# A change to a kernel

A Trainium2 kernel in Tile. Each change is traced through the code before it is run; then its result is given, and at the end why.

## The inputs

From the reference program:

~~~python
kernel_name = 'mk_conv_attn_hybrid_d2_conv_nchw256_1e4387'
~~~

The reference program's inputs, by name, type and shape:

~~~text
x: float32 [4, 256, 64, 64]
L0_conv_w_off: float32 [27, 256, 3, 3]
L0_conv_b_off: float32 [27]
L0_conv_w_conv: float32 [256, 256, 3, 3]
L1_attn_gamma: float32 [256]
L1_attn_beta: float32 [256]
L1_attn_Wq: float32 [256, 256]
L1_attn_Wk: float32 [256, 256]
L1_attn_Wv: float32 [256, 256]
L1_attn_Wg: float32 [256, 256]
L1_attn_bg: float32 [256]
L1_attn_Wo: float32 [256, 256]
L1_attn_bo: float32 [256]
L1_ffn_router_w: float32 [8, 256]
L1_ffn_w1: float32 [8, 256, 256]
L1_ffn_b1: float32 [8, 256]
L1_ffn_w2: float32 [8, 256, 256]
L1_ffn_b2: float32 [8, 256]
~~~

## The kernel

This version passes the check below. Parts that the changes do not touch are left out, as marked.

~~~python
import math
from contextlib import ExitStack
import concourse.bass as bass
import concourse.tile as tile
from concourse import mybir
from concourse.masks import make_identity
from concourse._compat import with_exitstack
F32 = mybir.dt.float32
I32 = mybir.dt.int32
AF = mybir.ActivationFunctionType
ALU = mybir.AluOpType
AX = mybir.AxisListType
PSUM = bass.MemoryType.PSUM
DRAM = bass.MemoryType.DRAM
P = 128
B, C, H, W = 4, 256, 64, 64
HW = H * W
NCH = C // P
K2 = 9
NR = HW // P
NOFF = 3 * K2
QUAD = 32
# ... lines 23 to 29 stand in the diff
STEPS = NR * K2
NGB = 10
AHEAD = NGB + 1
LOAD_AHEAD = 6
FIRST = 32
EARLY = 3
PERIOD = 22
NBLK = HW // BLK
GROUP = 8
EPS = 1e-5
HALVES = 2
HB = NBLK // HALVES
TOK = B * HB * BLK
# ... lines 43 to 50 left out
NG = B * NT
ROW = C + 4
ATT_SCALE = 1.0 / math.sqrt(DHEAD) / math.sqrt(HW)
@with_exitstack
def conv_attn_moe_kernel(
# ... lines 56 to 70 left out
    router_w: bass.AP,
# ... lines 72 to 75 left out
    out: bass.AP,
):
    nc = tc.nc
    V, S, T, G = nc.vector, nc.scalar, nc.tensor, nc.gpsimd
    const = ctx.enter_context(tc.tile_pool(name="const", bufs=1))
    dram = ctx.enter_context(tc.tile_pool(name="dram", bufs=1, space=DRAM))
    ident = const.tile([P, P], F32, name="ident")
# ... lines 83 to 89 stand in the diff
        mv = m.rearrange("p (g s) -> p g s", s=size)
        G.memset(m, value)
        G.affine_select(
            out=mv, in_=mv, compare_op=ALU.is_ge, fill=0.0, base=0,
            pattern=[[-size, P // size], [0, size]], channel_multiplier=1,
        )
        G.affine_select(
            out=mv, in_=mv, compare_op=ALU.is_ge, fill=0.0, base=size - 1,
            pattern=[[size, P // size], [0, size]], channel_multiplier=-1,
        )
        return m
    def per_channel(ap, name):
        t = const.tile([P, NCH], F32, name=name)
        with nc.allow_non_contiguous_dma(reason="a small vector, one element per partition"):
            nc.sync.dma_start(t, ap.rearrange("(ch p) -> p ch", p=P))
        return t
    def load_weight(pool, ap, name):
# ... lines 107 to 114 stand in the diff
                T.transpose(tp[:, ch * P : (ch + 1) * P], w[:, ch * P : (ch + 1) * P], ident)
            wT = pool.tile([P, C], F32, name=f"{name}_wT{n}", tag="sT")
            S.copy(wT, tp)
            for ch in range(NCH):
                T.matmul(
                    pr[:, n, :], wT[:, ch * P : (ch + 1) * P], rw[:, ch, :],
                    start=(ch == 0), stop=(ch == NCH - 1),
                )
# ... lines 123 to 144 stand in the diff
        st = pool.tile([P, NT, V.BN_STATS_DIM], F32, name=f"{name}_st", tag="ln_st")
        mv = pool.tile([P, NT, V.BN_AGGR_DIM], F32, name=f"{name}_mv", tag="ln_mv")
        for i in range(NT):
            V.bn_stats(st[:, i, :], src[:, i, :])
            V.bn_aggr(mv[:, i, :], st[:, i, :])
        r = rstd_of(pool, mv[:, :, 1], NT, name, twice)
        for i in range(NT):
            V.tensor_scalar(
                dst[:, i, :], src[:, i, :], mv[:, i, 0:1], r[:, i : i + 1],
                ALU.subtract, ALU.mult,
            )
    tables = [dram.tile([TH * TW, 2 * C], F32, name=f"table{b}") for b in range(B)]
    t1 = [
        [dram.tile([P, NT, CR], F32, name=f"t1_{b}_{j}") for j in range(NBLK)]
        for b in range(B)
    ]
    with ExitStack() as actx:
        aw = actx.enter_context(tc.tile_pool(name="a_w", bufs=1))
# ... lines 163 to 165 left out
        atmp = actx.enter_context(tc.tile_pool(name="a_tmp", bufs=1))
        ag = actx.enter_context(tc.tile_pool(name="a_gather", bufs=1))
        asm = actx.enter_context(tc.tile_pool(name="a_sm", bufs=5))
        ast = actx.enter_context(tc.tile_pool(name="a_stage", bufs=2))
        ps_tp = actx.enter_context(tc.tile_pool(name="ps_tp", bufs=4, space=PSUM))
        ps_om = actx.enter_context(tc.tile_pool(name="ps_om", bufs=2, space=PSUM))
        ps_acc = actx.enter_context(tc.tile_pool(name="ps_acc", bufs=2, space=PSUM))
        group_mean = block_diagonal(aw, "group_mean", GROUP, 1.0 / GROUP)
        xraw = {}
        def load_image(b):
            t = ax.tile([P, NCH, HW], F32, name=f"xraw{b}", tag="xraw")
            for ch in range(NCH):
                for h in range(2):
                    cols = slice(h * HW // 2, (h + 1) * HW // 2)
# ... lines 180 to 185 left out
        woff_sb = aw.tile([P, NCH, 3, 3, QUAD], F32, name="woff_sb")
        V.memset(woff_sb, 0.0)
        for ch in range(NCH):
# ... lines 189 to 192 left out
        boff_sb = aw.tile([3 * QUAD, 1], F32, name="boff_sb")
        V.memset(boff_sb, 0.0)
        nc.sync.dma_start(boff_sb[QUAD : QUAD + NOFF], b_off.unsqueeze(1))
        tap_sum = aw.tile([3 * QUAD, NOFF], F32, name="tap_sum")
        for kj in range(3):
            ps = slice(kj * QUAD, (kj + 1) * QUAD)
            V.tensor_copy(tap_sum[ps], ident[ps, kj * QUAD : kj * QUAD + NOFF])
        ocs = [aw.tile([3 * QUAD, RB, W], F32, name=f"oc{n}") for n in range(3)]
        for oc in ocs:
            V.memset(oc, 0.0)
# ... lines 203 to 209 stand in the diff
            tv = tables[b].rearrange("(y x) (two c) -> y x two c", x=TW, two=2)
            zv = zeros.rearrange("p (a two c) -> p a two c", a=1, two=2)
            nc.sync.dma_start(tv[0, 1 : W + 1, 0, :], zeros[:W, :C])
            nc.sync.dma_start(tv[H, 1 : W + 1, 1, :], zeros[:W, :C])
            nc.sync.dma_start(tv[H + 1], zv[:TW, 0])
            nc.sync.dma_start(tv[: H + 1, 0], zv[: H + 1, 0])
            nc.sync.dma_start(
                tv[: H + 1, W + 1 :], zv[: H + 1].to_broadcast([H + 1, 2, 2, C])
            )
        grid = aw.tile([P, 2, NR, K2], F32, name="grid")
        taps = aw.tile([P, 2, NR, K2], F32, name="taps")
        gi = atmp.tile([P, 2, NR, K2], I32, name="gi", tag="ki32")
        for half in range(2):
            ps = slice(half * 64, half * 64 + 64)
            G.iota(gi[ps, 0], pattern=[[2, NR], [0, K2]], base=half - 1, channel_multiplier=0)
            G.iota(gi[ps, 1], pattern=[[0, NR], [0, K2]], base=-1, channel_multiplier=1)
        V.tensor_copy(grid, gi)
        ti = atmp.tile([P, 2, NR, K2], I32, name="ti", tag="ki32")
        G.iota(ti[:, 0], pattern=[[0, NR], [1, 3], [0, 3]], base=0, channel_multiplier=0)
        G.iota(ti[:, 1], pattern=[[0, NR], [0, 3], [1, 3]], base=0, channel_multiplier=0)
        V.tensor_copy(taps, ti)
        params, stores = {}, {}
        def pieces(b):
            first, later = [], []
            xr = xraw[b]
            st = asm.tile([P, NCH, NBLK, V.BN_STATS_DIM], F32, name=f"gst{b}", tag="gst", bufs=1)
            mv = asm.tile([P, NCH, V.BN_AGGR_DIM], F32, name=f"gmv{b}", tag="gmv", bufs=2)
            gm = asm.tile([P, NCH], F32, name=f"gm{b}", tag="gm", bufs=2)
            dv = asm.tile([P, NCH], F32, name=f"dv{b}", tag="dv", bufs=2)
            nb = asm.tile([P, NCH], F32, name=f"nb{b}", tag="nb", bufs=2)
# ... lines 240 to 242 left out
            def stats(ch, j):
                V.bn_stats(st[:, ch, j, :], xr[:, ch, j * BLK : (j + 1) * BLK])
                if j == NBLK - 1:
                    V.bn_aggr(mv[:, ch, :], st[:, ch].rearrange("p j s -> p (j s)"))
            def group_of(src):
                pm.append(ps_om.tile([P, NCH], F32, name=f"pm{b}_{len(pm)}", tag="om"))
                T.matmul(pm[-1], group_mean, src, start=True, stop=True)
            def deviations():
                V.tensor_copy(gm, pm[0])
                V.tensor_tensor(dv, mv[:, :, 0], gm, ALU.subtract)
                V.tensor_tensor(dv, dv, dv, ALU.mult)
                V.tensor_tensor(dv, dv, mv[:, :, 1], ALU.add)
            def shift():
                V.scalar_tensor_tensor(nb, gm, -1.0, rs, ALU.mult, ALU.mult)
            n = FIRST
            out_ = later if b else first
            for ch in range(NCH):
                for j in range(NBLK):
                    out_.append((n, lambda ch=ch, j=j: stats(ch, j)))
                    n += 1
            out_.append((n + 1, lambda: group_of(mv[:, :, 0])))
            out_.append((n + 2, deviations))
            out_.append((n + 3, lambda: group_of(dv)))
            out_.append((n + 4, lambda: V.tensor_scalar(ve, pm[1], EPS, None, ALU.add)))
            out_.append(
                (n + 5, lambda: G.tensor_tensor(rs, ve, nhalf[:, :NCH], ALU.pow))
            )
            out_.append((n + 7, shift))
# ... lines 271 to 273 left out
            om = atmp.tile([P, NR, NOFF], F32, name=f"om{b}", tag="om") if b else None
            def block(q, at, table=True, offsets=True, alone=False):
# ... lines 276 to 280 left out
                def norm(ch):
                    if ch == 0:
# ... lines 283 to 286 left out
                        if lo > y0:
                            G.memset(t["xs"][:, :, 0, :], 0.0)
                        if hi < y0 + RB + 2:
                            G.memset(t["xs"][:, :, RB + 1, :], 0.0)
                    to, of = t["xs"][:, ch, lo - y0 : hi - y0], xrv[:, ch, lo:hi]
                    scale, bias = rs[:, ch : ch + 1], nb[:, ch : ch + 1]
                    if alone:
                        V.tensor_scalar(to, of, scale, bias, ALU.mult, ALU.add)
                    else:
                        S.activation(to, of, AF.Identity, bias=bias, scale=scale)
# ... lines 297 to 304 left out
                def leave(i):
# ... lines 306 to 308 left out
                    S.copy(zt[:, i, :], t["tp"])
# ... lines 310 to 320 left out
                def rows_of(n):
                    if n == 0:
                        t["po"] = ps_om.tile([3 * QUAD, RB, W], F32, name=f"po{b}_{q}", tag="om")
# ... lines 324 to 330 left out
                def shifted(kj):
                    ps = slice(kj * QUAD, (kj + 1) * QUAD)
                    to = slice(max(0, 1 - kj), W - max(0, kj - 1))
                    of = slice(max(0, kj - 1), W - max(0, 1 - kj))
                    S.activation(
                        oc[ps, :, to], t["po"][ps, :, of], AF.Identity, bias=boff_sb[ps]
                    )
                def summed(half):
                    if half == 0:
                        t["pt"] = ps_om.tile([P, NT, NOFF], F32, name=f"pt{b}_{q}", tag="om")
                    ocf = oc.rearrange("p y x -> p (y x)")
                    for i in range(half * 2, half * 2 + 2):
# ... lines 343 to 346 left out
                def kept():
                    of[q] = om[:, rows_in(q), :] if b else atmp.tile(
                        [P, NT, NOFF], F32, name=f"om{b}_{q}", tag="om_", bufs=2
# ... lines 350 to 369 left out
            def positions(rows, given, at, each):
# ... lines 371 to 382 left out
                def placed():
                    V.tensor_tensor(
                        tmp("pos", "pos"),
                        given()[:, :, : 2 * K2].rearrange("p r (k two) -> p two r k", two=2),
                        grid[:, :, rows], ALU.add,
                    )
# ... lines 389 to 401 left out
                def add(a, c):
# ... lines 403 to 409 left out
                def other():
# ... lines 411 to 452 left out
            for q in range(EARLY, NBLK):
                at = (q - 2) * NT * K2 + 12
# ... lines 455 to 463 left out
        ss, tps, sTs, accs, outs, last_corner = {}, {}, {}, {}, {}, {}
# ... lines 465 to 479 left out
        def corner0(n):
            b, r, k = split(n)
            ss[n] = asm.tile([P, C], F32, name=f"s{n}", tag="s")
# ... lines 483 to 486 left out
        def corner(n, c):
            if 0 <= n < B * STEPS:
                b, r, k = split(n)
                last_corner[n] = V.scalar_tensor_tensor(
                    ss[n], gs[n % NGB][:, c * C : (c + 1) * C],
                    params[b][1][:, c, r, k : k + 1], ss[n], ALU.mult, ALU.add,
# ... lines 493 to 497 left out
        def turned(n):
            s = ss.pop(n)
# ... lines 500 to 504 left out
        def to_sbuf(n):
            sTs[n] = asm.tile([P, C], F32, name=f"sT{n}", tag="sT")
            S.copy(sTs[n], tps.pop(n))
        def product(n):
            b, r, k = split(n)
            if k == 0:
                accs[n // K2] = ps_acc.tile([P, BLK], F32, name=f"acc{b}_{r}", tag="acc")
# ... lines 512 to 517 left out
                for ch in range(NCH):
                    T.matmul(
                        accs[n // K2][:, C:CR], xraw[b][:, ch, r * P : (r + 1) * P],
                        rwc_sb[:, ch, :], start=False, stop=False,
                    )
            sT = sTs.pop(n)
            for ch in range(NCH):
                T.matmul(
                    accs[n // K2][:, :CR], sT[:, ch * P : (ch + 1) * P], wconv_sb[:, ch, k, :],
                    start=False, stop=(k == K2 - 1 and ch == NCH - 1),
                )
        def done(tile_):
            b, r = divmod(tile_, NR)
            if r % NT == 0:
                outs[b] = ast.tile([P, NT, CR], F32, name=f"o{b}_{r}", tag="o")
            S.copy(outs[b][:, r % NT, :], accs.pop(tile_)[:, :CR])
            if r % NT == NT - 1:
                nc.sync.dma_start(t1[b][r // NT], outs[b])
        borders(0)
        todo = {}
        for when, fn in pieces(0):
            todo.setdefault(when, []).append(fn)
        routed(
            [wconv_sb[:, ch, k, :] for k in range(K2) for ch in range(NCH)], rwc_sb, ps_tp, ps_om,
# ... lines 542 to 544 left out
        with tc.manual_schedule(engines=order):
# ... lines 546 to 552 left out
            for n in range(total + 2):
                b, at = divmod(n + LOAD_AHEAD, STEPS)
                if at == 0 or n == 0:
                    if b + 1 < B:
# ... lines 557 to 559 left out
                        for when, fn in pieces(b + 1):
                            todo.setdefault(b * STEPS + when, []).append(fn)
# ... lines 562 to 572 left out
                for fn in todo.pop(n, ()):
                    fn()
                if n % 2 == 0 and n + NGB < total:
                    g = gather(n + NGB)
                    tc.add_manual_dep(
# ... lines 578 to 581 left out
                        reason="the next gather's buffer",
# ... lines 583 to 585 left out
    STATE = BLK * C // P
    early_state = state_pool.tile([P, HB * B * STATE], F32, name="early_state")
    state = [
        [
            early_state[:, (j * B + b) * STATE : (j * B + b + 1) * STATE] if j < HB
            else state_pool.tile([P, STATE], F32, name=f"st{b}_{j}")
# ... lines 592 to 595 left out
    t2 = {
        (b, j): dram.tile([P, NT, C], F32, name=f"t2_{b}_{j}")
        for b in range(B) for j in range(HB)
# ... lines 599 to 601 left out
    def token_major(b, j):
        return state[b][j].rearrange("p (t c) -> p t c", c=C)
    def transpose_in(psum_pool, src, name):
        for ch in range(NCH):
            tp = psum_pool.tile([P, BLK], F32, name=f"{name}_{ch}", tag="tp")
# ... lines 607 to 613 left out
    def project(psum_pool, w, src, ch, name):
        ps = psum_pool.tile([P, BLK], F32, name=name, tag="mm")
        for ci in range(NCH):
            T.matmul(
                ps, w[:, ci, ch * P : (ch + 1) * P], src[:, ci, :],
                start=(ci == 0), stop=(ci == NCH - 1),
            )
        return ps
    route_pool = ctx.enter_context(tc.tile_pool(name="route", bufs=1))
    wctx = ctx.enter_context(ExitStack())
# ... lines 624 to 630 stand in the diff
    nc.sync.dma_start(bo_sb[:, :C], bo.partition_broadcast(P))
    bo_c = per_channel(bo, "bo_c")
    rsum = route_pool.tile([P, NE], F32, name="rsum")
    gamma_c = per_channel(gamma, "gamma_c")
    beta_c = per_channel(beta, "beta_c")
    bg_c = per_channel(bg, "bg_c")
    with ExitStack() as bctx:
        bw = bctx.enter_context(tc.tile_pool(name="b_w", bufs=1))
        bt = bctx.enter_context(tc.tile_pool(name="b_t", bufs=3))
        bs = bctx.enter_context(tc.tile_pool(name="b_s", bufs=2))
        bqk = bctx.enter_context(tc.tile_pool(name="b_qk", bufs=2 * B + 3))
        ps_tp = bctx.enter_context(tc.tile_pool(name="ps_tpb", bufs=3, space=PSUM))
        ps_mm = bctx.enter_context(tc.tile_pool(name="ps_mmb", bufs=4, space=PSUM))
        wq_sb = load_weight(bw, wq, "wq_sb")
        wk_sb = load_weight(bw, wk, "wk_sb")
        with ExitStack() as ectx:
            et = ectx.enter_context(tc.tile_pool(name="e_t", bufs=1))
            ps_e = ectx.enter_context(tc.tile_pool(name="ps_e", bufs=1, space=PSUM))
# ... lines 649 to 655 stand in the diff
                        pb[:, n, :], alike[:, ch, :] if n == 0 else ones, rw_sb[:, ch, :],
# ... lines 657 to 672 stand in the diff
                        mn[:, ch, :], tp, AF.Identity,
                        scale=gamma_c[:, ch : ch + 1], bias=beta_c[:, ch : ch + 1],
                    )
                q = bqk.tile([P, NCH, BLK], F32, name=f"q{b}_{j}", tag="qk")
                k = bqk.tile([P, NCH, BLK], F32, name=f"k{b}_{j}", tag="qk")
                for w, dst, n in ((wq_sb, q, "q"), (wk_sb, k, "k")):
                    for ch in range(NCH):
                        S.copy(dst[:, ch, :], project(ps_mm, w, mn, ch, f"p{n}{b}_{j}_{ch}"))
                qs.append(q)
                ks.append(k)
            for s_ in range(B):
                for t_ in range(B):
                    for ch in range(NCH):
                        junk = bs.tile([P, BLK], F32, name=f"junk{s_}{t_}{ch}_{j}", tag="junk")
                        V.scalar_tensor_tensor(
                            junk, qs[s_][:, ch, :], 1.0, ks[t_][:, ch, :],
# ... lines 689 to 694 stand in the diff
        T.matmul(pl, head_sum, per_ch.rearrange("p ch n -> p (ch n)"), start=True, stop=True)
        rows = NCH * B
        lg = bw.tile([P, rows, B], F32, name="lg")
        V.tensor_scalar(lg, pl.rearrange("p (r t) -> p r t", t=B), ATT_SCALE, None, ALU.mult)
        mx = bw.tile([P, rows], F32, name="mx")
        V.tensor_reduce(mx, lg, AX.X, ALU.max)
        V.tensor_tensor(
            lg, lg, mx.unsqueeze(2).to_broadcast([P, rows, B]), ALU.subtract
        )
        S.activation(lg, lg, AF.Exp)
        V.tensor_reduce(mx, lg, AX.X, ALU.add)
        V.reciprocal(mx, mx)
        V.tensor_tensor(
            att.rearrange("p ch s t -> p (ch s) t"), lg,
            mx.unsqueeze(2).to_broadcast([P, rows, B]), ALU.mult,
        )
    xs_rows = [dram.tile([NE * CAP + TB, ROW], F32, name=f"xs_rows{g}") for g in range(HALVES)]
    ys_rows = [dram.tile([2 * TOK, C], F32, name=f"ys_rows{g}") for g in range(HALVES)]
    gates = route_pool.tile([P, NBLK, 2, NG], F32, name="gates")
    rank_i = route_pool.tile([P, NE], I32, name="rank_i")
    G.iota(rank_i, pattern=[[-1, NE]], base=NE, channel_multiplier=0)
# ... lines 716 to 718 left out
    G.iota(base0_i, pattern=[[CAP, NE]], base=0, channel_multiplier=0)
# ... lines 720 to 722 left out
    G.memset(earlier, 1.0)
    G.affine_select(
# ... lines 725 to 729 left out
    same_expert = route_pool.tile([P, NE, NG], F32, name="same_expert")
    G.memset(same_expert, 1.0)
    G.memset(same_expert[:, :, 0:1], 0.0)
    place_i = route_pool.tile([P, NT], I32, name="place_i")
    G.iota(place_i, pattern=[[1, NT]], base=0, channel_multiplier=NT)
    place = route_pool.tile([P, NT, ROW - C], F32, name="place")
    G.memset(place, 0.0)
    V.tensor_copy(place[:, :, 0], place_i)
    plan_pool = ctx.enter_context(tc.tile_pool(name="plan", bufs=1, side="right"))
    no_row = plan_pool.tile([P, ROW], F32, name="no_row")
    G.memset(no_row, 0.0)
    G.memset(no_row[:, C : C + 1], float(TOK))
    def over_experts(ap):
        return ap.unsqueeze(2).to_broadcast([P, NG, NE])
    def over_tiles(ap):
        return ap.unsqueeze(1).to_broadcast([P, NG, NE])
    def first_max(pool, lg, name, which):
        m = pool.tile([P, NG], F32, name=f"m{which}_{name}", tag=f"top_m{which}")
        V.tensor_reduce(m, lg, AX.X, ALU.max)
        oh = pool.tile([P, NG, NE], F32, name=f"oh{which}_{name}", tag=f"top_oh{which}", bufs=1)
        V.tensor_tensor(oh, lg, over_experts(m), ALU.is_equal)
        V.tensor_tensor(oh, oh, over_tiles(rank), ALU.mult)
        mr = pool.tile([P, NG], F32, name=f"mr{which}_{name}", tag=f"top_mr{which}")
# ... lines 753 to 755 left out
    bu = ctx.enter_context(tc.tile_pool(name="d_u", bufs=B + 2, side="right"))
    bs = ctx.enter_context(tc.tile_pool(name="d_s", bufs=2, side="right"))
    ps_s = ctx.enter_context(tc.tile_pool(name="ps_sd", bufs=1, space=PSUM))
    with ExitStack() as bctx:
        bt = bctx.enter_context(tc.tile_pool(name="d_t", bufs=2))
        ps_mm = bctx.enter_context(tc.tile_pool(name="ps_mmd", bufs=3, space=PSUM))
        ps_o = bctx.enter_context(tc.tile_pool(name="ps_od", bufs=2, space=PSUM))
        ts, gs, os_, pvs, pos_, lns, us, ss, bases = {}, {}, {}, {}, {}, {}, {}, {}, {}
        def value(j, t_, ch):
            if t_ == 0 and ch == 0:
                for s_ in range(B):
                    os_[j, s_] = bt.tile(
                        [P, NCH, BLK], F32, name=f"mix{s_}_{j}", tag="o", bufs=B
                    )
            pv = pvs[j, t_, ch] = project(
                ps_mm, wv_sb, channel_major(t_, j), ch, f"pv{t_}_{j}_{ch}"
            )
            if t_ == 0:
                for s_ in range(B):
                    S.activation(
                        os_[j, s_][:, ch, :], pv, AF.Copy, scale=att[:, ch, s_, 0:1]
                    )
        def mixed(j, t_, ch, images=range(B)):
            for s_ in images:
                o, a = os_[j, s_][:, ch, :], att[:, ch, s_, t_ : t_ + 1]
                V.scalar_tensor_tensor(o, pvs[j, t_, ch], a, o, ALU.mult, ALU.add)
        def gate(j, b):
            g = gs[j, b] = bt.tile([P, NCH, BLK], F32, name=f"gate{b}_{j}", tag="g")
            for ch in range(NCH):
                S.activation(
                    g[:, ch, :],
                    project(ps_mm, wg_sb, channel_major(b, j), ch, f"pg{b}_{j}_{ch}"),
                    AF.Sigmoid, bias=bg_c[:, ch : ch + 1],
                )
        def residual(j, b):
            for i in range(0, NT, 2):
                t = ts[j, b, i] = bt.tile(
# ... lines 793 to 799 stand in the diff
                V.tensor_tensor(o[:, ch, :], o[:, ch, :], g[:, ch, :], ALU.mult)
        def output(j, b):
            o = os_.pop((j, b))
            for i in range(0, NT, 2):
                po = ps_o.tile([P, 2, BLK], F32, name=f"po{b}_{j}_{i}", tag="po")
                pos_[j, b, i] = po
                for n in range(2):
                    for ch in range(NCH):
                        T.matmul(
                            po[:, n, :CR], o[:, ch, (i + n) * P : (i + n + 1) * P],
                            wo_sb[:, ch, :], start=(ch == 0), stop=(ch == NCH - 1),
                        )
# ... lines 812 to 818 stand in the diff
            for i in range(0, NT, 2):
                po, t = pos_.pop((j, b, i)), ts.pop((j, b, i))
                V.tensor_tensor(r[:, i : i + 2, :], po[:, :, :C], t[:, :, :C], ALU.add)
                n = b * NT + i
                V.tensor_tensor(
                    ss[j][:, n : n + 2, :], po[:, :, C:CR], t[:, :, C:], ALU.add
# ... lines 825 to 855 stand in the diff
                    u[:, i, :C], x_[:, i, :], AF.Identity,
                    bias=nb[:, n : n + 1], scale=r[:, n : n + 1],
# ... lines 858 to 865 stand in the diff
            V.tensor_tensor(lg, lg, mean, ALU.add)
            m1, oh1, mr1 = first_max(bs, lg, f"{j}", 1)
            V.scalar_tensor_tensor(lg, oh1, -3.0e38, lg, ALU.mult, ALU.add)
            m2, oh2, _ = first_max(bs, lg, f"{j}", 2)
            dl = bs.tile([P, NG], F32, name=f"dl{j}", tag="dl")
            V.tensor_tensor(dl, m1, m2, ALU.subtract)
            S.activation(gates[:, j, 0], dl, AF.Sigmoid)
            S.activation(gates[:, j, 1], dl, AF.Sigmoid, scale=-1.0)
            for b in range(B):
                S.copy(us[j, b][:, :, C + 1], mr1[:, b * NT : (b + 1) * NT])
            c = bs.tile([P, NE, NG], F32, name=f"c{j}", tag="c", bufs=1)
            V.tensor_tensor(c.rearrange("p e n -> p n e"), oh1, oh2, ALU.add)
            upto = bs.tile([P, NE, NG], F32, name=f"upto{j}", tag="upto", bufs=1)
            V.tensor_tensor_scan(
                upto.rearrange("p e n -> p (e n)"),
                same_expert.rearrange("p e n -> p (e n)"),
                c.rearrange("p e n -> p (e n)"), 0.0, ALU.mult, ALU.add,
            )
            picked[j] = c, upto, oh1, oh2
        def count(j):
            c, upto, oh1, oh2 = picked[j]
            pp = ps_s.tile([P, NE * NG + NE], F32, name=f"pp{j}", tag="small")
            of_tiles = pp[:, : NE * NG]
            T.matmul(of_tiles, ones, upto.rearrange("p e n -> p (e n)"), start=True, stop=False)
            T.matmul(
                of_tiles, not_earlier, c.rearrange("p e n -> p (e n)"), start=False, stop=True
            )
            T.matmul(pp[:, NE * NG :], ones, upto[:, :, NG - 1], start=True, stop=True)
            picked[j] = pp, oh1, oh2
        waiting = []
        scattered = []
        def placed(j):
            pp, oh1, oh2 = picked.pop(j)
            base = bases[j - 1] if j % HB else base0
            pos = bs.tile([P, NG, NE], F32, name=f"pos{j}", tag="lg", bufs=1)
            V.tensor_tensor(
                pos, pp[:, : NE * NG].rearrange("p (e n) -> p n e", n=NG), over_tiles(base),
                ALU.add,
            )
            after = bs.tile([P, NE], F32, name=f"base{j}", tag="base")
            V.tensor_tensor(after, pp[:, NE * NG :], base, ALU.add)
            bases[j] = after
            slots = bs.tile([P, 2, NG], I32, name=f"slots{j}", tag="slots")
            for k, oh in enumerate((oh1, oh2)):
                V.tensor_tensor(oh, oh, pos, ALU.mult)
                row = bs.tile([P, NG], F32, name=f"row{j}_{k}", tag="row")
                V.tensor_reduce(row, oh, AX.X, ALU.add)
                V.tensor_copy(slots[:, k], row)
            waiting.extend(
                (us[j, n // NT], slots, n, k, xs_rows[j // HB])
                for n in range(NG) for k in range(2)
            )
        def scatter(most):
            for _ in range(min(most, len(waiting))):
                u, slots, n, k, rows_ = waiting.pop(0)
                s = G.indirect_dma_start(
                    out=rows_,
                    out_offset=bass.IndirectOffsetOnAxis(ap=slots[:, k, n : n + 1], axis=0),
                    in_=u[:, n % NT, :], in_offset=None,
                )
                in_turn(s, issued[-1:])
                scattered.append(s)
                tc.declare_no_dep(s.ins, group="scatter", reason="disjoint rows")
                tc.add_to_no_dep_group("scatter", s.ins)
        def block(j):
            last = j > 0
# ... lines 932 to 959 stand in the diff
                mixed(j, 3, 1, [b])
                gated(j, b)
            output(j, 0)
            gate(j, 2)
            for ch in range(NCH):
# ... lines 965 to 993 stand in the diff
            base = bases[(g + 1) * HB - 1]
            ends = plan_pool.tile([P, NE], I32, name=f"ends{g}")
            V.tensor_copy(ends, base)
            nt = bs.tile([P, NE], I32, name=f"nt{g}", tag="nt", bufs=1)
            V.tensor_tensor(base, base, base0, ALU.subtract)
            V.tensor_scalar(base, base, float(TB - 1), None, ALU.add)
            V.tensor_copy(nt, base)
            V.tensor_single_scalar(nt, nt, TB.bit_length() - 1, ALU.arith_shift_right)
            ntf = bs.tile([P, NE], F32, name=f"ntf{g}", tag="ntf", bufs=1)
            V.tensor_copy(ntf, nt)
            yield
            cum = bs.tile([P, NE], F32, name=f"cum{g}", tag="cum", bufs=1)
            V.tensor_copy(cum[:, 0:1], ntf[:, 0:1])
            for e in range(1, NE):
                V.tensor_tensor(
                    cum[:, e : e + 1], cum[:, e - 1 : e], ntf[:, e : e + 1], ALU.add
                )
            yield
            past = bs.tile([P, NTILE, NE], F32, name=f"past{g}", tag="past", bufs=1)
            V.tensor_tensor(
                past, tile_f.unsqueeze(2).to_broadcast([P, NTILE, NE]),
                cum.unsqueeze(1).to_broadcast([P, NTILE, NE]), ALU.is_ge,
            )
            ef = bs.tile([P, NTILE], F32, name=f"ef{g}", tag="ef", bufs=1)
            V.tensor_reduce(ef, past, AX.X, ALU.add)
            yield
            V.tensor_tensor(
                past, past, ntf.unsqueeze(1).to_broadcast([P, NTILE, NE]), ALU.mult
            )
            off = bs.tile([P, NTILE], F32, name=f"off{g}", tag="off", bufs=1)
            V.tensor_reduce(off, past, AX.X, ALU.add)
            yield
            V.tensor_tensor(off, tile_f, off, ALU.subtract)
            V.tensor_scalar(off, off, float(TB), None, ALU.mult)
            V.scalar_tensor_tensor(off, ef, float(CAP), off, ALU.mult, ALU.add)
            V.tensor_scalar(off, off, float(NE * CAP), None, ALU.min)
            V.tensor_scalar(ef, ef, float(NE - 1), None, ALU.min)
# ... lines 1031 to 1036 left out
            V.tensor_scalar(tile_rank, ef, -1.0, float(NE), ALU.mult, ALU.add)
            plans[g] = ends, tile_row, tile_e, tile_rank
        def fill(g):
            for e in range(-1, NE):
# ... lines 1041 to 1045 left out
                s = nc.sync.dma_start(
                    xs_rows[g][bass.ds(end, TB)].rearrange("(p t) c -> p t c", p=P),
                    no_row.unsqueeze(1).to_broadcast([P, NTB, ROW]),
                )
                tc.declare_no_dep(s.ins, group="scatter", reason="disjoint rows")
                tc.add_to_no_dep_group("scatter", s.ins)
                yield
        tile_i = bs.tile([P, NTILE], I32, name="tile_i", tag="ef", bufs=1)
        G.iota(tile_i, pattern=[[1, NTILE]], base=0, channel_multiplier=0)
# ... lines 1055 to 1057 left out
        def experts_in():
            b1_sb = bs.tile([P, NCH, NE], F32, name="b1_sb", tag="b1", bufs=1)
            nc.sync.dma_start(b1_sb, b1.rearrange("(ch p) e -> p ch e", p=P))
            for e in range(NE):
                for w, at in ((w1, 0), (w2, W1ROW)):
                    nc.sync.dma_start(
                        experts[:, e, at : at + NCH * C].rearrange(
# ... lines 1065 to 1076 left out
        for j in range(NBLK):
            block(j)
            if j == HB:
# ... lines 1080 to 1083 left out
            if j == HB + 1:
# ... lines 1085 to 1094 left out
    def fetch(n):
        g, q = tiles[n]
        row = nc.sync.value_load(plans[g][1][0:1, q : q + 1], min_val=0, max_val=NE * CAP)
        xts[n] = mt.tile([P, NTB, ROW], F32, name=f"xt{n}", tag="xt", bufs=XTS)
# ... lines 1099 to 1101 left out
    def weights1(n):
        g, q = tiles[n]
        which[n] = S.value_load(plans[g][2][0:1, q : q + 1], min_val=0, max_val=NE - 1)
        w1s[n] = mw.tile([P, W1ROW], F32, name=f"w1_{n}", tag="w1")
        S.copy(
            w1s[n], experts[:, bass.ds(which[n], 1), :W1ROW].rearrange("p e w -> p (e w)")
        )
    def weights2(n):
        w2s[n] = mw.tile([P, WROW - W1ROW], F32, name=f"w2_{n}", tag="w2")
        S.copy(
            w2s[n],
            experts[:, bass.ds(which.pop(n), 1), W1ROW:].rearrange("p e w -> p (e w)"),
        )
    def turned_in(n):
# ... lines 1116 to 1118 left out
        for ch in range(NCH):
# ... lines 1120 to 1126 left out
        V.tensor_scalar(
            second, xt[:, :, C + 1], plans[g][3][:, q : q + 1], float(TOK),
            ALU.not_equal, ALU.mult,
        )
        places[n] = mt.tile([P, NTB], I32, name=f"to{n}", tag="to", bufs=8)
        V.tensor_tensor(places[n], second, xt[:, :, C], ALU.add)
    def hidden(n):
        w, xT = w1s.pop(n), xTs.pop(n)
        w1_sb = w[:, : NCH * C].rearrange("p (ch o) -> p ch o", ch=NCH)
        hTs[n] = mt.tile([P, NCH, TB], F32, name=f"hT{n}", tag="hT")
        for f in range(NCH):
# ... lines 1138 to 1143 left out
            S.activation(
                hTs[n][:, f, :], ph, AF.Gelu,
                bias=w[:, NCH * C + f : NCH * C + f + 1],
            )
    def result(n):
        g, q = tiles[n]
        w, hT, xt = w2s.pop(n), hTs.pop(n), xts.pop(n)
        w2_sb = w[:, : NCH * C].rearrange("p (ch o) -> p ch o", ch=NCH)
        py = ps_y.tile([P, NTB, C], F32, name=f"py{n}", tag="y")
# ... lines 1153 to 1159 left out
        V.tensor_tensor(
            y, py, w[:, NCH * C :].unsqueeze(1).to_broadcast([P, NTB, C]), ALU.add
        )
        V.tensor_tensor(y, y, xt[:, :, :C], ALU.add)
        to = places.pop(n)
        for i in range(NTB):
            s = G.indirect_dma_start(
# ... lines 1167 to 1171 left out
            tc.declare_no_dep(s.ins, group=f"results {g}", reason="disjoint rows")
# ... lines 1173 to 1182 left out
    def results(g, n):
        j, b, i = ends_at(g, n)
        yv = ys_rows[g].rearrange("(k b j p t) c -> k b j p t c", k=2, b=B, j=HB, p=P)
# ... lines 1186 to 1195 left out
        else:
            rs[g, n] = token_major(b, g * HB + j)[:, i : i + 2]
    def weighed(g, n, k):
        j, b, i = ends_at(g, n)
        r, yk = rs[g, n], yks.pop((g, n, k))
        for t in range(2):
            m = b * NT + i + t
            V.scalar_tensor_tensor(
                r[:, t, :], yk[:, t, :], gates[:, g * HB + j, k, m : m + 1], r[:, t, :],
                ALU.mult, ALU.add,
            )
    def leaving(g, n):
# ... lines 1208 to 1211 left out
        r = rs.pop((g, n))
        tp = (ps_f if g == 0 else ps_tp).tile([P, NCH, 2 * P], F32, name=f"tpo{g}_{n}", tag="tp")
        for ch in range(NCH):
# ... lines 1215 to 1218 left out
        S.copy(oTs[g][:, :, i * P : (i + 2) * P], tp)
    def stored(g, n):
        j, b, i = ends_at(g, n)
        if i:
            first = (g * HB + j) * BLK
            nc.sync.dma_start(
                out[b].rearrange("(ch p) h w -> p ch (h w)", p=P)[:, :, first : first + BLK],
                oTs[g],
            )
    last = NBLK - 1
    planning, filling = plan(1), fill(1)
# ... lines 1230 to 1241 stand in the diff
    for n in range(PIECES):
        when = NTILE + 4 + 2 * n
        at(when, lambda n=n: results(0, n))
        at(when + 2, lambda n=n: (weighed(0, n, 0), weighed(0, n, 1)))
# ... lines 1246 to 1251 stand in the diff
        weights1(0)
        turned_in(0)
        weights1(1)
        turned_in(1)
        hidden(0)
        weights2(0)
        for n in range(total):
# ... lines 1259 to 1267 left out
            for fn in between.pop(n, ()):
                fn()
            scatter(1)
# ... lines 1271 to 1282 left out
def kernel(**inputs):
# ... lines 1284 to 1287 left out
    laid = {
# ... lines 1289 to 1301 left out
        "router_w": a["L1_ffn_router_w"].T,
# ... lines 1303 to 1309 left out
    for name, v in laid.items():
        v = np.ascontiguousarray(v)
        arrays[f"in_{name}"] = v
        args.append(
            nc.dram_tensor(f"in_{name}", v.shape, mybir.dt.from_np(v.dtype), kind="ExternalInput").ap()
        )
    args.append(nc.dram_tensor("out_0", (B, C, H, W), F32, kind="ExternalOutput").ap())
# ... lines 1317 to 1320 left out
~~~

## The check

Each version is built for the chip and then run in the instruction-level simulator with its race detector on. The run must end, and the outputs must be finite and agree with the reference within bounds. A version can fail by a data race, a semaphore race, a deadlock, NaN or inf, wrong values, a read of memory that it has not written, or a refusal by the build. The simulator fills memory that was never written with NaN and refuses most reads of bytes that still belong to an earlier tile. Tile gives a tile its slot at its first write; tiles of one tag take their slots in the order in which the code first writes them, while other ready work may be reordered; a deadlock over slots is found when the kernel is built. The race detector takes semaphore waits and drains, with what follows from them, as order. Queue order serves between TensorE's matmuls and transposes, except in the row-tile case below; on another engine it does not order a compute instruction's write after an earlier compute instruction's read, whatever the distance. It also counts as data races, when nothing orders them, two engines on one PSUM bank and 32-partition quadrant, reads included; two matmuls from different row tiles of one tiling mode into one bank and quadrant; and two Pool instructions in which different Q7 cores both read or both write the same 16 partitions, the cores being counted from each operand's start partition. A wait on an engine's compute instruction covers its earlier compute instructions. Most reads of SBUF or PSUM bytes last written under another tensor's name are refused, padding included.

## Change 1, to the kernel above

~~~diff
--- before.py
+++ after.py
@@ -23,7 +23,8 @@
 TH, TW = H + 2, W + 3
 HEADS, DHEAD = 8, 32
 NE = 8
-CR = C + NE
+NX = NE + 1
+CR = C + NX
 BLK = 512
 NT = BLK // P
 RB = BLK // W
@@ -83,7 +84,7 @@
     make_identity(nc, ident)
     ones = const.tile([P, P], F32, name="ones")
     G.memset(ones, 1.0)
-    nhalf = const.tile([P, 4], F32, name="nhalf")
+    nhalf = const.tile([P, 8], F32, name="nhalf")
     G.memset(nhalf, -0.5)
     def block_diagonal(pool, name, size, value):
         m = pool.tile([P, P], F32, name=name)
@@ -107,8 +108,13 @@
         t = pool.tile([P, NCH, ap.shape[1]], F32, name=name)
         nc.sync.dma_start(t, ap.rearrange("(ch p) o -> p ch o", p=P))
         return t
+    def load_router(pool, name):
+        t = pool.tile([P, NCH, NX], F32, name=name)
+        G.memset(t[:, :, NE:], -1.0 / C)
+        nc.sync.dma_start(t[:, :, :NE], router_w.rearrange("(ch p) o -> p ch o", p=P))
+        return t
     def routed(rows, rw, ps_turned, ps_out, pool, name):
-        pr = ps_out.tile([P, len(rows), NE], F32, name=f"{name}_pr", tag="om")
+        pr = ps_out.tile([P, len(rows), NX], F32, name=f"{name}_pr", tag="om")
         for n, w in enumerate(rows):
             tp = ps_turned.tile([P, C], F32, name=f"{name}_tp{n}", tag="tp")
             for ch in range(NCH):
@@ -123,22 +129,21 @@
         for n, w in enumerate(rows):
             V.tensor_copy(w[:, C:], pr[:, n, :])
     issued = []
+    fixed = []
     def in_turn(ins, others):
-        for other in others:
+        for other in others if not fixed else ():
             tc.add_manual_dep(
                 ins.ins, other.ins.name,
                 mybir.DependencyInfo(mybir.DependencyClass.NoSync, mybir.DependencyReason.DATA),
                 reason="order of issue",
             )
-    def rstd_of(pool, var, n, name, twice=False, into=None):
+    def rstd_of(pool, var, n, name, twice=False):
         ve = pool.tile([P, n], F32, name=f"{name}_ve", tag=f"ve{n}")
         if twice:
             V.tensor_scalar(ve, var, 1.0 + EPS, EPS * EPS, ALU.mult, ALU.add)
         else:
             V.tensor_scalar(ve, var, EPS, None, ALU.add)
-        r = into
-        if into is None:
-            r = pool.tile([P, n], F32, name=f"{name}_rstd", tag=f"rstd{n}")
+        r = pool.tile([P, n], F32, name=f"{name}_rstd", tag=f"rstd{n}")
         issued.append(G.tensor_tensor(r, ve, nhalf[:, :n], ALU.pow))
         return r
     def layernorm(pool, dst, src, name, twice=False):
@@ -203,7 +208,7 @@
         wconv_sb = aw.tile([P, NCH, K2, CR], F32, name="wconv_sb")
         for ch in range(NCH):
             nc.sync.dma_start(wconv_sb[:, ch, :, :C], w_conv[ch * P : (ch + 1) * P])
-        rwc_sb = load_weight(aw, router_w, "rwc_sb")
+        rwc_sb = load_router(aw, "rwc_sb")
         zeros = aw.tile([P, 2 * C], F32, name="zeros")
         G.memset(zeros, 0.0)
         def borders(b):
@@ -624,7 +629,7 @@
     dw = wctx.enter_context(tc.tile_pool(name="d_w", bufs=1))
     wv_sb = load_weight(dw, wv, "wv_sb")
     wg_sb = load_weight(dw, wg, "wg_sb")
-    rw_sb = load_weight(dw, router_w, "rw_sb")
+    rw_sb = load_router(dw, "rw_sb")
     wo_sb = dw.tile([P, NCH, CR], F32, name="wo_sb")
     nc.sync.dma_start(wo_sb[:, :, :C], wo.rearrange("(ch p) o -> p ch o", p=P))
     bo_sb = dw.tile([P, CR], F32, name="bo_sb")
@@ -649,7 +654,7 @@
             routed([wo_sb[:, ch, :] for ch in range(NCH)], rw_sb, ps_tp, ps_e, et, "wo")
             alike = et.tile([P, NCH, P], F32, name="alike")
             V.tensor_copy(alike, bo_c.unsqueeze(2).to_broadcast([P, NCH, P]))
-            pb = ps_e.tile([P, 2, NE], F32, name="pb", tag="om")
+            pb = ps_e.tile([P, 2, NX], F32, name="pb", tag="om")
             for n in range(2):
                 for ch in range(NCH):
                     T.matmul(
@@ -657,16 +662,23 @@
                         start=(ch == 0), stop=(ch == NCH - 1),
                     )
             V.tensor_copy(bo_sb[:, C:], pb[:, 0, :])
-            V.tensor_copy(rsum, pb[:, 1, :])
+            V.tensor_copy(rsum, pb[:, 1, :NE])
         head_sum = block_diagonal(bw, "head_sum", DHEAD, 1.0)
         parts = bw.tile([P, NCH, B * B, NBLK], F32, name="parts")
+        loaded = []
+        def with_bias(b, j):
+            G.dma_start(
+                t1[b][j], bo_sb.unsqueeze(1).to_broadcast([P, NT, CR]), accum_op=ALU.add
+            )
         for j in range(NBLK):
             qs, ks = [], []
             for b in range(B):
-                rows = bt.tile([P, NT, CR], F32, name=f"bt{b}_{j}", tag="t")
-                nc.sync.dma_start(rows, t1[b][j])
-                t = rows[:, :, :C]
+                t = bt.tile([P, NT, C], F32, name=f"bt{b}_{j}", tag="t")
+                nc.sync.dma_start(t, t1[b][j][:, :, :C])
                 layernorm(bs, t, t, f"l1_{b}_{j}", twice=True)
+                if loaded:
+                    with_bias(*loaded.pop())
+                loaded.append((b, j))
                 mn = channel_major(b, j)
                 for ch, tp in transpose_in(ps_tp, t, f"tpb{b}_{j}"):
                     S.activation(
@@ -689,6 +701,7 @@
                             ALU.mult, ALU.mult,
                             accum_out=parts[:, ch, s_ * B + t_, j : j + 1],
                         )
+        with_bias(*loaded.pop())
         per_ch = bw.tile([P, NCH, B * B], F32, name="per_ch")
         V.tensor_reduce(per_ch, parts, AX.X, ALU.add)
         pl = ps_mm.tile([P, NCH * B * B], F32, name="pl", tag="mm")
@@ -793,7 +806,6 @@
                     [P, 2, CR], F32, name=f"dt{b}_{j}_{i}", tag="t", bufs=4
                 )
                 nc.sync.dma_start(t, t1[b][j][:, i : i + 2])
-                V.tensor_tensor(t, t, bo_sb.unsqueeze(1).to_broadcast([P, 2, CR]), ALU.add)
         def gated(j, b):
             o, g = os_[j, b], gs.pop((j, b))
             for ch in range(NCH):
@@ -812,7 +824,7 @@
         def added(j, b):
             r = token_major(b, j)
             if b == 0:
-                ss[j] = bs.tile([P, NG, NE], F32, name=f"s{j}", tag="s")
+                ss[j] = bs.tile([P, NG, NX], F32, name=f"s{j}", tag="s")
                 lns[j] = tuple(
                     bs.tile([P, NG], F32, name=f"{n}{j}", tag=n) for n in ("rstd", "shift")
                 )
@@ -825,31 +837,37 @@
                 )
             if j < HB:
                 nc.sync.dma_start(t2[b, j], r)
-        def stats(j, b):
-            x_ = token_major(b, j)
-            st = bs.tile([P, NT, V.BN_STATS_DIM], F32, name=f"l3st{b}_{j}", tag="ln_st")
-            mv = bs.tile([P, NT, V.BN_AGGR_DIM], F32, name=f"l3mv{b}_{j}", tag="ln_mv")
+        def squares(j, b):
+            x_, mean = token_major(b, j), ss[j][:, :, NE:]
+            u = us[j, b] = bu.tile([P, NT, ROW], F32, name=f"u{b}_{j}", tag="u")
+            S.activation(
+                u[:, :, C:], place, AF.Copy, bias=float((b * HB + j % HB) * BLK)
+            )
+            if b % 2 == 0:
+                lns[j, b // 2] = bs.tile([P, 2 * NT], F32, name=f"l3var{b}_{j}", tag="var")
             for i in range(NT):
-                V.bn_stats(st[:, i, :], x_[:, i, :])
-            for i in range(NT):
-                V.bn_aggr(mv[:, i, :], st[:, i, :])
-            rstd_of(
-                bs, mv[:, :, 1], NT, f"l3_{b}_{j}", into=lns[j][0][:, b * NT : (b + 1) * NT]
+                n = b * NT + i
+                S.activation(
+                    u[:, i, :C], x_[:, i, :], AF.Square, bias=mean[:, n],
+                    accum_out=lns[j, b // 2][:, n % (2 * NT)].unsqueeze(1),
+                )
+        def pair(half):
+            return slice(half * 2 * NT, (half + 1) * 2 * NT)
+        def rstd(j, half):
+            var = lns.pop((j, half))
+            V.tensor_scalar(var, var, 1.0 / C, EPS, ALU.mult, ALU.add)
+            issued.append(
+                G.tensor_tensor(lns[j][0][:, pair(half)], var, nhalf, ALU.pow)
             )
             in_turn(issued[-1], scattered)
             scattered.clear()
-            lns[j, b] = mv
-        def shift(j, b):
-            r, nb = (x[:, b * NT : (b + 1) * NT] for x in lns[j])
-            mv = lns.pop((j, b))
-            V.scalar_tensor_tensor(nb, mv[:, :, 0], -1.0, r, ALU.mult, ALU.mult)
+        def shift(j, half):
+            r, nb = (x[:, pair(half)] for x in lns[j])
+            V.tensor_tensor(nb, ss[j][:, pair(half), NE], r, ALU.mult)
         def normed(j, b):
             x_ = token_major(b, j)
             r, nb = lns[j]
-            u = us[j, b] = bu.tile([P, NT, ROW], F32, name=f"u{b}_{j}", tag="u")
-            S.activation(
-                u[:, :, C:], place, AF.Copy, bias=float((b * HB + j % HB) * BLK)
-            )
+            u = us[j, b]
             for i in range(NT):
                 n = b * NT + i
                 S.activation(
@@ -858,8 +876,8 @@
                 )
         picked = {}
         def pick(j):
-            r, nb = lns.pop(j)
-            lg = ss.pop(j)
+            r, nb = lns[j]
+            lg = ss.pop(j)[:, :, :NE]
             mean = bs.tile([P, NG, NE], F32, name=f"mean{j}", tag="lg", bufs=1)
             V.tensor_tensor(mean, over_tiles(rsum), over_experts(nb), ALU.mult)
             V.tensor_tensor(lg, lg, over_experts(r), ALU.mult)
@@ -932,28 +950,31 @@
             value(j, 0, 0)
             value(j, 0, 1)
             value(j, 1, 0)
-            value(j, 1, 1)
             residual(j, 0)
             if last:
-                shift(j - 1, 3)
-                normed(j - 1, 3)
+                rstd(j - 1, 1)
+            mixed(j, 1, 0)
+            value(j, 1, 1)
+            if last:
+                shift(j - 1, 1)
+            mixed(j, 1, 1)
             gate(j, 0)
             if last:
                 pick(j - 1)
             value(j, 2, 0)
-            mixed(j, 1, 0)
+            mixed(j, 2, 0)
             if last:
+                normed(j - 1, 2)
                 count(j - 1)
             value(j, 2, 1)
-            mixed(j, 1, 1)
+            mixed(j, 2, 1)
             if last:
+                normed(j - 1, 3)
                 placed(j - 1)
             scatter(14)
+            residual(j, 1)
             value(j, 3, 0)
-            mixed(j, 2, 0)
-            residual(j, 1)
             value(j, 3, 1)
-            mixed(j, 2, 1)
             gate(j, 1)
             for b in range(2):
                 mixed(j, 3, 0, [b])
@@ -965,29 +986,27 @@
                 mixed(j, 3, ch, [2, 3])
             output(j, 1)
             added(j, 0)
-            stats(j, 0)
             scatter(4)
             gated(j, 2)
             gate(j, 3)
             added(j, 1)
-            shift(j, 0)
-            normed(j, 0)
-            stats(j, 1)
-            scatter(4)
+            squares(j, 0)
             output(j, 2)
             residual(j, 2)
             gated(j, 3)
+            squares(j, 1)
             output(j, 3)
-            shift(j, 1)
-            normed(j, 1)
+            scatter(4)
             added(j, 2)
-            stats(j, 2)
+            rstd(j, 0)
             scatter(5)
             residual(j, 3)
-            shift(j, 2)
-            normed(j, 2)
+            squares(j, 2)
             added(j, 3)
-            stats(j, 3)
+            shift(j, 0)
+            squares(j, 3)
+            normed(j, 0)
+            normed(j, 1)
             scatter(len(waiting))
         plans = {}
         def plan(g):
@@ -1230,12 +1249,13 @@
     between = {}
     def at(n, fn):
         between.setdefault(n, []).append(fn)
-    at(0, lambda: (shift(last, 3), normed(last, 3)))
-    at(2, lambda: pick(last))
-    at(3, lambda: count(last))
-    at(4, lambda: placed(last))
+    at(0, lambda: rstd(last, 1))
+    at(1, lambda: (shift(last, 1), normed(last, 2)))
+    at(2, lambda: (pick(last), normed(last, 3)))
+    at(4, lambda: count(last))
+    at(5, lambda: placed(last))
     for n in range(6):
-        at(6 + n, lambda: next(planning, None))
+        at(7 + n, lambda: next(planning, None))
     for n in range(NE + 1):
         at(40 + n, lambda: next(filling, None))
     PIECES = 2 * HB * B
@@ -1246,6 +1266,7 @@
         at(when + 3, lambda n=n: leaving(0, n))
         at(when + 4, lambda n=n: stored(0, n))
     with tc.manual_schedule(engines={nc.sync.engine, nc.gpsimd.engine}):
+        fixed.append(True)
         total = len(tiles)
         for n in range(FETCH):
             fetch(n)
~~~

### Trace

1. Hunks in order.
- `NX = 9`, `CR = 265`: widens `t1`, `wconv_sb`, `wo_sb`, `bo_sb`, `outs`, and the PSUM slices `[:, :CR]`, `[:, C:CR]`.
- `nhalf` [P,4] to [P,8].
- `load_router`: [P,2,9]; GpSimd memset of column 8 to -1/C, DMA into columns 0..7. `pr` becomes [P,rows,9].
- `fixed` switches `in_turn` off; `rstd_of` loses `into`.
- `rwc_sb`, `rw_sb` come from `load_router`; `pb` [P,2,9]; `rsum` takes `:NE`.
- Phase b: `t` loads only `:C`; `with_bias` adds `bo_sb` into `t1[b][j]` by an accumulating GpSimd DMA; the vector add in `residual` goes.
- `ss[j]` [P,16,9]; `stats` becomes `squares`, `pair`, `rstd`; new tag `var`; `u` moves to `squares`.
- `pick` keeps `lns[j]` and slices `:NE`.
- `block` and the `at` schedule are reordered; `fixed.append(True)`.

2. PSUM sizes. `pr` for the convolution has 18 rows: 18×9×4 = 648 B, under 2048. `acc` is [P,512] and uses columns 0..264. `po` is [P,2,512], each `n` its own bank, N = 265 ≤ 512. No pool gains a bank. The matmul that opens `acc` (lines 512 to 517) is left out; the printed slices all follow `CR`.

3. Does column `NE` hold minus the mean? `routed` writes `w[:, C:] = w[:, :C] @ rw`, so column C+8 is -rowsum/C. `product` adds `xraw @ rwc_sb` into `C:CR`, giving -mean of the residual term. `pb[:,0]` is `alike @ rw_sb`, giving -mean(bo), copied by `V.tensor_copy(bo_sb[:, C:], pb[:, 0, :])`, nine columns on both sides. `added` sums `po[:, :, C:CR]` and `t[:, :, C:]` into nine columns of `ss[j]`. The same linear path feeds the logits, so column 8 is -mean of `r`. The memset covers `[:, :, NE:]` and the DMA `[:, :, :NE]`: all nine columns are written before the first matmul reads them.

4. `with_bias`. Accumulate is issued by `G`, which the Trainium skill page "DMA: Bandwidth & Descriptors" requires; it also warns that an accumulate beside another access of the same bytes needs a wait. Trips: (0,0) loads, `loaded` is empty; at (b=1,j=0) `with_bias(0,0)`; at (0,1) `with_bias(3,0)`; the line after the loop handles (3,7). That makes 32 tiles, each once. The earlier accesses are the store in `done` and `nc.sync.dma_start(t, t1[b][j][:, :, :C])`; the later one is the load in `residual`. All name the pool tile `t1[b][j]` and none sits in a no-dep group, so Tile draws waits write-after-read and read-after-write. The layernorm input is thus loaded without bias. The source repeats by broadcast, the destination names each element once. `bo_sb` is complete in `ectx` beforehand.

5. `squares`. `AF.Square` with `bias=mean[:, n]`: `mean` is [P,16,1], so `mean[:, n]` is [P,1] fp32 in SBUF; the result is (x - mean)², summed over 256 into `accum_out`. Columns: b=0 gives n%8 = 0..3, b=1 gives 4..7, b=2 (n = 8..11) gives 0..3 of a new tile, b=3 gives 4..7. Each column is written once. `rstd` scales by 1/C, adds EPS, and raises [P,8] to `nhalf` [P,8]; all operands start at partition 0 in SBUF. `shift` gives nb = (-mean)·r, equal to the former value. `normed` overwrites `u[:, i, :C]` after the squares, a tracked write after write.

6. Order of producers. `added(j,b)` precedes `squares(j,b)` for b = 0..3. `rstd(j,0)` follows `squares(j,1)`; `shift(j,0)` precedes `normed(j,0)`, `normed(j,1)`. In block j+1: `rstd(j,1)`, `shift(j,1)`, then `pick(j)`, which reads all 16 columns of `r` and `nb` and runs after the shift read of column 8; it alters only `:NE`. `pick` writes `us[j,b][:, :, C+1]` after the `place` copy in `squares`; `normed(j,2)`, `normed(j,3)` touch only `:C` and come before `placed` and `scatter(14)`. In the tail: at 0 rstd, 1 shift and normed 2, 2 pick and normed 3, 4 count, 5 placed, planning from 7; `bases[7]` exists by then.

7. Tag `u`, `bufs = B + 2 = 6`: can it deadlock? Block j writes four tiles while four of block j-1 may live, so two must be freed. `placed(j-1)` queues 32 scatters, 8 per image. Issued: 14, then 4 (total 18) before `squares(j,0)`; images 0 and 1 are done at 16. `squares(j,0)` and `squares(j,1)` take the two spare slots. `scatter(4)` gives 22, `scatter(5)` gives 27; `squares(j,2)` and `squares(j,3)` reuse the slots of images 0 and 1. The last 5 go at block end. In block j+1 `squares(j+1,0)` needs image 2 of j-1, issued a block earlier. The dependency `in_turn(issued[-1], scattered)` points at earlier scatters only, and `in_turn(s, issued[-1:])` at an earlier pow; those pows need squares whose slots were freed by still earlier scatters. No cycle forms.

8. Other tags. `var` (2 slots): (j,0) is freed by `rstd(j,0)`, (j,1) by `rstd(j,1)` in the next block before `squares(j+1,0)`. `s`, `rstd`, `shift` (2 slots): j is last read in block j+1 before `added(j+1,0)`. Tag `mm` (3 slots): pv00 and pv01 are freed by the scalar copies; pv10 by `mixed(j,1,0)`; pv11 by `mixed(j,1,1)` before the two of `gate(j,0)`; pv30 and pv31 stay, and `gate(j,1)` uses the third slot twice in turn, each freed by its sigmoid. Scalar and vector reads of one `pv` do not coincide: t_=0 is scalar only. Tag `t` (4 slots): `residual(j,0)`, `(j,1)` hold four; `residual(j,2)` follows `added(j,0)` and `added(j,1)`; `output(j,3)` waits for a `po` slot that `added(j,1)` freed. With 2 `po` slots and two tiles per `output`, `output(j,3)` in fact needs `added(j,2)`, which needs `output(j,2)` and `residual(j,2)`, both earlier; the order `output(j,1)` before `added(j,0)` has that shape and resolves the same way, since `added` runs on another engine.

9. `fixed`. Inside the manual schedule `in_turn` adds nothing; those edges were NoSync issue order, and GpSimd order is fixed there. `rstd(last,1)` at n=0 waits on `squares(last,3)`, whose slot needs scatters of block 6, issued in block 7. Tail scatters start after `placed` at n=5, one per step, 32 by n=36; `fill(1)` begins at 40. The lines that order fetches of half 1 against them are left out.

10. Space: growth is 72 B in `wconv_sb`×2, 64 B per `s` slot, 32 B per `var` slot, while `ln_st` and `ln_mv` leave `bs`; small. Precision: the mean comes through fp32 matmuls and the variance is centred, so error stays small.

11. No fault follows from the printed lines. The riskiest new access is the accumulate into `t1[b][j]`, closed by the tracked load `nc.sync.dma_start(t, t1[b][j][:, :, :C])` before it and the load in `residual` after it. Second is slot pressure on `u`, closed by the count of 18 scatters before the first square. A pass is the forecast.

Verdict before the run: it passes the check (chance of passing: 70 in 100).

### Result

The version passed the check. It also gave the right result on a Trainium2 chip.

## Why change 1 passed

A near version produced NaN or inf:

~~~text
NonfiniteError: ys_rows0_22534 has 65536 nan elements, 100%
~~~

From that version to this one:

~~~diff
--- before.py
+++ after.py
@@ -841,4 +841,7 @@
             x_, mean = token_major(b, j), ss[j][:, :, NE:]
             u = us[j, b] = bu.tile([P, NT, ROW], F32, name=f"u{b}_{j}", tag="u")
+            S.activation(
+                u[:, :, C:], place, AF.Copy, bias=float((b * HB + j % HB) * BLK)
+            )
             if b % 2 == 0:
                 lns[j, b // 2] = bs.tile([P, 2 * NT], F32, name=f"l3var{b}_{j}", tag="var")
@@ -866,7 +869,4 @@
             r, nb = lns[j]
             u = us[j, b]
-            S.activation(
-                u[:, :, C:], place, AF.Copy, bias=float((b * HB + j % HB) * BLK)
-            )
             for i in range(NT):
                 n = b * NT + i
~~~

The weak place is the tail `u[:, :, C:]` of each row, which two ScalarE instructions write. The `place` copy fills all four columns, C to C+3, and `pick` then puts `mr1` into column C+1. The change moves `pick(j - 1)` ahead of `normed(j - 1, 2)` and `normed(j - 1, 3)`, so the copy has to come earlier. It does: `S.activation(u[:, :, C:], place, AF.Copy, ...)` stands in `squares`, and all four `squares` of a block precede its `pick`. The rule comes from the code: Tile keeps two writes of the same bytes in program order, and the last one stays.

The near version left the copy in `normed`. For images 2 and 3 (image 3 alone in the last block) it ran after `pick` and replaced `mr1` with `place` column 1 plus the bias, at least 4096, never a rank of 1 to 8. `ALU.not_equal, ALU.mult` then made `second` equal `TOK` for both picks, so the first-pick rows of those images in `ys_rows0` were never written. The message fits: 65536 = 128×2×256, likely one load in `results` (left out). Before the change the copy in `normed` was safe, since every `normed` preceded `pick`. On a chip the near version would read stale rows (not run).

The trace in hindsight. Step 6 decided it: it saw `pick` write column C+1 "after the `place` copy in `squares`" and `normed` touch only `:C`. Step 8 is false in "a `po` slot that `added(j,1)` freed"; with 2 slots and 2 tiles per `output`, it is `added(j,2)`, as the step itself corrects. Step 10's "72 B in `wconv_sb`×2" is false: 2×9×4 = 72 B in all. Steps 2 and 9 rested on left-out lines; the pass, with the chip's right result, settles both for this input.

To carry over. When a reordering moves one step ahead of another, list every write to the columns of the tile they share and check which lands last. A wide initialising copy such as `u[:, :, C:]` has to precede the narrow write into column C+1 for every image.
